# A change to a kernel

A Trainium2 kernel in raw Bass. Each change is traced through the code before it is run; then its result is given, and at the end why.

## The inputs

The reference program's inputs, by name, type and shape:

~~~text
L0_attn_hidden_states: float32 [32, 256, 128]
L0_attn_Wq: float32 [128, 128]
L0_attn_Wk: float32 [128, 128]
L0_attn_Wv: float32 [128, 128]
L0_attn_Wg: float32 [128, 128]
L0_attn_Wo: float32 [128, 128]
L0_attn_lepe_w: float32 [128, 1, 5]
L0_attn_lepe_b: float32 [128]
L0_ffn_W: float32 [128, 128]
L0_ffn_Wp: float32 [32, 128]
L0_ffn_bp: float32 [32]
L0_ffn_sim: float32 [32, 4]
L0_ffn_temp: float32 [1]
L0_ffn_Wd0: float32 [1, 128]
L0_ffn_Wu0: float32 [128, 1]
L0_ffn_Wd1: float32 [2, 128]
L0_ffn_Wu1: float32 [128, 2]
L0_ffn_Wd2: float32 [4, 128]
L0_ffn_Wu2: float32 [128, 4]
L0_ffn_Wd3: float32 [8, 128]
L0_ffn_Wu3: float32 [128, 8]
L1_attn_W: float32 [128, 384]
L1_attn_b: float32 [384]
L1_ffn_w_gate: float32 [16, 128]
L1_ffn_w1_e: float32 [16, 64, 128]
L1_ffn_w3_e: float32 [16, 64, 128]
L1_ffn_w2_e: float32 [16, 128, 64]
L1_ffn_w1_s: float32 [128, 128]
L1_ffn_w3_s: float32 [128, 128]
L1_ffn_w2_s: float32 [128, 128]
~~~

## The kernel

This version passes the check below. Parts that the changes do not touch are left out, as marked.

~~~python
from contextlib import ExitStack
import numpy as np
import concourse.bass as bass
from concourse import mybir
ALU = mybir.AluOpType
ACT = mybir.ActivationFunctionType
AX = mybir.AxisListType
F32 = mybir.dt.float32
F32R = mybir.dt.float32r
BF16 = mybir.dt.bfloat16
P = 128
SEQ = 256
TILES = 4
BLOCK = TILES * P
# ... lines 15 to 33 left out
WEIGHT_COLS = {}
CONST_COLS = {}
def _place(table, parts):
    at = 0
# ... lines 38 to 41 left out
N_WEIGHT = _place(WEIGHT_COLS, [("w1", ALLCH * P), ("w3", ALLCH * P), ("qk", 2 * P), ("g", P), ("v", P), ("base", P),
                                ("proj", PROJ), ("logit", len(RANKS)), ("down", RANK_PAD), ("cq", P), ("ck", P),
                                ("cv", P), ("gate", EXPERTS)])
W_LATE, W_SPLIT = WEIGHT_COLS["w3"][1], WEIGHT_COLS["v"][1]
W_SMALL = WEIGHT_COLS["down"][1] - WEIGHT_COLS["proj"][0]
N_CONST = _place(CONST_COLS, [("w2", ALLCH * P), ("sel_exp", CHUNKS * P), ("ident", P), ("wo", P), ("cos", BLOCK),
                              ("sin", BLOCK), ("hmask", P), ("hmask8", HEADS), ("taps", TAPS), ("tapb", 1),
                              ("bp", PROJ), ("bcq", 1), ("bck", 1), ("bcv", P), ("causal", P), ("order", len(RANKS)),
                              ("before", GROUPS * GROUPS), ("temp", 1), ("wp", P), ("sim", len(RANKS)),
                              ("bprep", P), ("ones", P), ("up", P), ("zero", TILES * EXPERTS),
                              ("carry", TILES * EXPERTS), ("half", TILES), ("neg_half", TILES), ("quarter", TILES),
                              ("inv_p", TILES), ("eps", TILES)])
C_LATE = CONST_COLS["sel_exp"][1]
LATE_LOADS = 2 + EXPERTS
# ... lines 56 to 65 stand in the diff
    return isinstance(i, int) and i < 3
def first_turn(i):
    return isinstance(i, int) and i == 0
def started(n):
    return not (isinstance(n, int) and n == 0)
def build(nc, x_dram, weight_dram, whole_dram, out_dram):
    blocks = x_dram.shape[0] // BLOCK
    turns = blocks + 4
    assert blocks % 2 == 0
    def is_last(n):
        return isinstance(n, int) and n == blocks - 1
    def live(n):
        return not isinstance(n, int) or 0 <= n < blocks
    x_view = x_dram.rearrange("(n t p) d -> n p t d", t=TILES, p=P)
    out_view = out_dram.rearrange("(n t p) d -> n p t d", t=TILES, p=P)
# ... lines 81 to 88 stand in the diff
        B0, B1 = bank[6:8]
        w_raw = sb("w_raw", [P, N_WEIGHT])
        w_hi = sb("w_hi", [P, W_SPLIT], F32R)
        w_lo = sb("w_lo", [P, W_SPLIT], F32R)
        whole = sb("whole", [P, N_CONST])
        def hi(name, a=0, b=None):
            lo_, up_ = WEIGHT_COLS[name]
            return w_hi[:, lo_ + a:(up_ if b is None else lo_ + b)]
        def lo(name, a=0, b=None):
            lo_, up_ = WEIGHT_COLS[name]
            return w_lo[:, lo_ + a:(up_ if b is None else lo_ + b)]
        def by_unit(name):
            a, b = WEIGHT_COLS[name]
            return w_raw[:, a:a + CHUNKS * P].rearrange("p (e c r) -> p c e r", e=EXPERTS, r=UNITS)
        def routed(ap):
            return ap[:, 0:CHUNKS * P].rearrange("p (c e r) -> p c e r", e=EXPERTS, r=UNITS)
        def shared(name):
            a, b = WEIGHT_COLS[name]
            return w_raw[:, a + CHUNKS * P:b]
        def const(name, parts=P):
            a, b = CONST_COLS[name]
            return whole[0:parts, a:b]
        ident = const("ident")
        mask = sb("mask", [P, 3 * P])
        spare = sb("spare", [P, 3 * P])
# ... lines 114 to 119 stand in the diff
        sim_sq = sb("sim_sq", [PROJ, 4])
        sim_n2 = sb("sim_n2", [PROJ, 4])
        sim_rn = sb("sim_rn", [PROJ, 4])
        sim_s = sb("sim_s", [PROJ, 4])
        b_logit = sb("b_logit", [P, LOGITS])
        foldT = sb("foldT", [P, 2 * P])
        m_qk = sb("m_qk", [P, P])
        r_b = sb("r_b", [P, 1])
        b_qk = sb("b_qk", [P, 1])
        w_cv = sb("w_cv", [P, CVW])
        b_cv = sb("b_cv", [P, CVW])
        x_in = sb("x_in", [P, 2, TILES, P])
        xT = [sb(f"x{k}T", [P, BLOCK]) for k in range(4)]
        x0T_hi = sb("x0T_hi", [P, BLOCK], F32R)
        x0T_lo = sb("x0T_lo", [P, BLOCK], F32R)
# ... lines 135 to 137 left out
        rope_c = sb("rope_c", [P, 2, BLOCK])
        rope_s = sb("rope_s", [P, 2, BLOCK])
        qk = sb("qk", [P, TILES, 2 * P])
        v_one = sb("v_one", [P, TILES, KV])
        gT = sb("gT", [P, BLOCK])
# ... lines 143 to 152 left out
        mixT = sb("mixT", [P, BLOCK])
        oT = sb("oT", [P, BLOCK])
        res = {k: sb(f"res{k}", [P, TILES, P]) for k in (0, 2, 3)}
        stats = [sb(f"stats{k}", [P, TILES, 6]) for k in range(4)]
        moment = [sb(f"moment{k}", [P, 8, TILES]) for k in range(4)]
        mean = [sb(f"mean{k}", [P, TILES]) for k in range(4)]
        shift = {k: sb(f"shift{k}", [P, TILES]) for k in (1, 2, 3)}
        rstd = [sb(f"rstd{k}", [P, TILES]) for k in range(4)]
# ... lines 161 to 208 left out
        count = sb("count", [P, TILES, EXPERTS])
        place = sb("place", [P, TILES, EXPERTS])
        tied = sb("tied", [P, TILES, EXPERTS])
        chosen = sb("chosen", [P, TILES, EXPERTS])
        wsel = sb("wsel", [P, TILES, EXPERTS])
        wsum = sb("wsum", [P, TILES])
        wsum_e = sb("wsum_e", [P, TILES])
        winv = sb("winv", [P, TILES])
        comb = sb("comb", [P, TILES, P])
        silu = sb("silu", [P, 2, BLOCK])
        gu = sb("gu", [P, 2, BLOCK])
        hid = sb("hid", [P, 2, BLOCK])
# ... lines 221 to 227 stand in the diff
        p_xT = [sig(f"p_x{k}T") for k in range(4)]
        a_xT = [sig(f"a_x{k}T") for k in range(4)]
        a_x0h, g_x0l, a_x3h, g_x3l = sig("a_x0h"), sig("g_x0l"), sig("a_x3h"), sig("g_x3l")
        p_qk, p_v, p_g, p_kv = sig("p_qk", 2), sig("p_v"), sig("p_g"), sig("p_kv")
        p_qT, p_vT, p_num = sig("p_qT"), sig("p_vT"), sig("p_num", SEQS)
        p_aT, p_y = sig("p_aT"), sig("p_y")
        v_rope, g_qk, a_v, a_g = sig("v_rope", 6), sig("g_qk", 2), sig("a_v"), sig("a_g")
        v_kv, a_qT, a_vT, a_tap, v_conv = sig("v_kv"), sig("a_qT"), sig("a_vT", SEQS), sig("a_tap"), sig("v_conv", TAPS - 1)
        a_mean, a_cent = sig("a_mean"), sig("a_cent", SEQS)
        v_den, v_rden, v_att = sig("v_den", SEQS), sig("v_rden"), sig("v_att", SEQS)
# ... lines 238 to 244 stand in the diff
        B_NORM2, B_LOGITS = 4, 7
        v_b, g_b, a_b, v_down, a_dnT = sig("v_b", 13), sig("g_b"), sig("a_b"), sig("v_down", len(RANKS) + 2), sig("a_dnT")
        a_small = sig("a_small")
        p_cq, p_cv, p_s, p_pT, p_av = sig("p_cq"), sig("p_cv", 2), sig("p_s", 2), sig("p_pT", 2), sig("p_av")
        a_cq, v_cv, v_max, g_max, a_exp, a_pT, v_rinv = (sig("a_cq"), sig("v_cv", 2), sig("v_max", 4), sig("g_max", 4),
                                                         sig("a_exp", 4), sig("a_pT", 2), sig("v_rinv"))
        p_fold, a_fold, v_fold = sig("p_fold"), sig("a_fold"), sig("v_fold")
        R_MASKED, R_TOP = 13, 17
        p_gate, a_ez, v_r, p_cT = sig("p_gate"), sig("a_ez"), sig("v_r", 29), sig("p_cT")
        p_G, p_U, p_w2 = sig("p_G", ALLCH), sig("p_U", ALLCH), sig("p_w2", ALLCH)
        a_silu, v_gu, v_hid = sig("a_silu", ALLCH), sig("v_gu", ALLCH), sig("v_hid", CHUNKS)
        block = ctx.enter_context(nc.Block())
        @block.sync
        def _(sp):
# ... lines 259 to 266 stand in the diff
            nc.sync.dma_start(whole[:, a + CHUNKS * P:b], whole_dram[:, a + CHUNKS * P:b]).then_inc(late_in.sem, 16)
            for e in range(EXPERTS):
                rows, cols = e * EF % P, a + e * EF // P * P
                nc.sync.dma_start(whole[e * UNITS:(e + 1) * UNITS, a:a + CHUNKS * P].rearrange("p (c d) -> p c d", d=P),
                                  whole_dram[rows:rows + EF, cols:cols + P].rearrange("(c r) d -> r c d", r=UNITS)
                                  ).then_inc(late_in.sem, 16)
            def load_after(n, half):
                sp.wait_ge(v_res[0].sem, v_res[0].at(n))
                nc.sync.dma_start(x_in[:, half], x_view[n + 2]).then_inc(x_ld[half].sem, 16)
            def store(n):
                sp.wait_ge(a_x4.sem, a_x4.at(n))
                nc.sync.dma_start(out_view[n], x4[:]).then_inc(x_st.sem, 16)
            for n in range(4):
# ... lines 280 to 286 left out
        def _(pe):
# ... lines 288 to 298 left out
            def raw(name, a=0, b=None):
                first, end = WEIGHT_COLS[name]
                return w_raw[:, first + a:(end if b is None else first + b)]
# ... lines 302 to 306 left out
            pe.wait_ge(id_in.sem, 16)
            def sim_norm():
                pe.wait_ge(v_sim.sem, 1)
                mm(B0[0:PROJ, 0:4], const("ones", PROJ)[:, 0:PROJ], sim_sq[:], start=True, stop=True).then_inc(p_sim.sem, 1)
            def sim_project():
                pe.wait_ge(v_sim.sem, 6)
                mm(B1[:, 0:4], const("wp", PROJ), sim_s[:], start=True, stop=True)
                mm(B1[:, 4:8], const("bprep", PROJ), sim_s[:], start=True, stop=True).then_inc(p_sim.sem, 1)
            def a_xT_(n, half, load):
                pe.wait_ge(x_ld[half].sem, x_ld[half].at(load))
                if started(n):
                    pe.wait_ge(v_mix.sem, v_mix.at(n - 1))
                transpose_tiles(A0, lambda t: x_in[:, half, t], ident).then_inc(p_xT[0].sem, 1)
            def a_vT_(n):
                if not started(n):
                    pe.wait_ge(setup_v.sem, 1)
                pe.wait_ge(g_x0l.sem, g_x0l.at(n))
                if started(n):
                    pe.wait_ge(v_res[0].sem, v_res[0].at(n - 1))
                mm3(A1[:], hi("v"), lo("v"), x0T_hi[:], x0T_lo[:]).then_inc(p_vT.sem, 1)
            def a_qk(n):
                for h, b in ((0, A0), (1, A1)):
                    if h == 1:
                        pe.wait_ge(a_vT.sem, a_vT.at(n))
                    for i in range(2):
                        xh, xl = tile(x0T_hi, 2 * h + i), tile(x0T_lo, 2 * h + i)
                        out = b[:, i * 2 * P:(i + 1) * 2 * P]
                        mm(out, xh, hi("qk"), start=True, stop=False)
                        mm(out, xh, lo("qk"), start=False, stop=False)
                        last = mm(out, xl, hi("qk"), start=False, stop=True)
                    last.then_inc(p_qk.sem, 1)
            def a_g_(n):
                pe.wait_ge(v_rope.sem, v_rope.at(n, 3))
                mm3(A0[:], hi("g"), lo("g"), x0T_hi[:], x0T_lo[:]).then_inc(p_g.sem, 1)
            def a_kv(n):
                if not started(n):
                    pe.wait_ge(setup_g.sem, 4)
                pe.wait_ge(g_qk.sem, g_qk.at(n))
                pe.wait_ge(a_v.sem, a_v.at(n))
                for s in range(SEQS):
                    for i in range(2):
                        last = mm(A1[:, s * SEQ:s * SEQ + KV], qk[:, 2 * s + i, P:2 * P], v_one[:, 2 * s + i, :],
                           start=i == 0, stop=i == 1)
                last.then_inc(p_kv.sem, 1)
            def a_v_(n):
                pe.wait_ge(a_cent.sem, a_cent.at(n))
                pe.wait_ge(v_rope.sem, v_rope.at(n))
                transpose_tiles(A1, lambda t: tile(v_cent, t), ident).then_inc(p_v.sem, 1)
            def a_qT_(n):
                pe.wait_ge(a_g.sem, a_g.at(n))
                pe.wait_ge(g_qk.sem, g_qk.at(n))
                transpose_tiles(A0, lambda t: qk[:, t, 0:P], ident).then_inc(p_qT.sem, 1)
# ... lines 359 to 368 left out
            def a_out(n):
                if not started(n):
                    pe.wait_ge(k_in.sem, 16)
                pe.wait_ge(g_oT.sem, g_oT.at(n))
                for t in range(TILES):
                    last = mm(tile(A1, t), tile(oT, t), const("wo"), start=True, stop=True)
                last.then_inc(p_y.sem, 1)
            def b_xT(n):
# ... lines 377 to 379 left out
                else:
                    pe.wait_ge(v_sim.sem, V_SIM)
                transpose_tiles(B0, lambda t: x1[:, t], ident).then_inc(p_xT[1].sem, 1)
            def b_small(n):
                pe.wait_ge(a_xT[1].sem, a_xT[1].at(n))
                a, b = WEIGHT_COLS["proj"][0], WEIGHT_COLS["down"][1]
                w = b - a
                for t in range(TILES):
                    last = mm(B0[:, t * w:(t + 1) * w], tile(xT[1], t), w_raw[:, a:b], start=True, stop=True)
                last.then_inc(p_small.sem, 1)
            def b_dnT(n):
                pe.wait_ge(v_down.sem, v_down.at(n))
                transpose_tiles(B0, lambda t: down_x[:, t].rearrange("p a r -> p (a r)"), ident, parts=3 * SUB).then_inc(p_dnT.sem, 1)
            def b_up(n):
                pe.wait_ge(a_dnT.sem, a_dnT.at(n))
                if started(n):
                    pe.wait_ge(a_ez.sem, a_ez.at(n - 1))
                else:
                    pe.wait_ge(a_sim.sem, 2)
                for t in range(TILES):
                    mm(tile(B1, t), tile(xT[1], t), raw("base"), start=True, stop=False)
                    last = mm(tile(B1, t), tile(downT, t), up_x[:], start=False, stop=True)
                last.then_inc(p_up.sem, 1)
            def c_xT(n):
# ... lines 404 to 410 stand in the diff
                pe.wait_ge(a_fold.sem, 1)
                pe.wait_ge(v_fold.sem, 3)
                wqT, wkT = foldT[:, 0:P], foldT[:, P:2 * P]
                mm(B1[:, 0:P], wqT, wkT, start=True, stop=True)
                mm(B1[:, P:P + 1], wkT, const("bcq"), start=True, stop=True)
                mm(B1[:, P + 1:P + 2], wqT, const("bck"), start=True, stop=True)
                mm(B1[:, P + 2:P + 3], const("ones"), b_qk[:], start=True, stop=True).then_inc(p_fold.sem, 1)
            def c_project(n):
                if not started(n):
                    pe.wait_ge(a_fold.sem, 5)
                pe.wait_ge(a_xT[2].sem, a_xT[2].at(n))
                mm(B1[:], m_qk[:], xT[2][:], start=True, stop=True).then_inc(p_cq.sem, 1)
            def c_value(n, half):
                pe.wait_ge(a_xT[2].sem, a_xT[2].at(n))
# ... lines 425 to 427 left out
                for i in range(2):
                    last = mm(b[:, i * SEQ:i * SEQ + CVW], tile(xT[2], 2 * half + i), w_cv[:], start=True, stop=True)
                last.then_inc(p_cv.sem, 1)
            def c_scores(n):
                for s, b in ((0, B0), (1, B1)):
                    pe.wait_ge(v_cv.sem, v_cv.at(n, s + 1))
                    q0, q1 = tile(cqT, 2 * s), tile(cqT, 2 * s + 1)
                    k0, k1 = tile(xT[2], 2 * s), tile(xT[2], 2 * s + 1)
# ... lines 436 to 454 left out
            def r_gate(n):
                pe.wait_ge(a_x3h.sem, a_x3h.at(n))
                for t in range(TILES):
                    last = mm(B1[:, t * EXPERTS:(t + 1) * EXPERTS], tile(xT[3], t), raw("gate"), start=True, stop=True)
# ... lines 459 to 489 left out
            def turn(i, odd, load=None):
# ... lines 491 to 499 left out
                if first_turn(i): sim_norm()
# ... lines 501 to 503 left out
                if first_turn(i): sim_project()
# ... lines 505 to 544 left out
                if first_turn(i): fold_keys()
# ... lines 546 to 548 left out
        def _(act):
# ... lines 550 to 552 left out
            def split_first():
                act.wait_ge(w_in.sem, 16)
                fn(w_hi[:, W_LATE:], w_raw[:, W_LATE:W_SPLIT], ACT.Copy).then_inc(setup_a.sem, 1)
            def sim_exp():
                act.wait_ge(v_sim.sem, 2)
                fn(escale[:], clamp_t[:], ACT.Exp).then_inc(a_sim.sem, 1)
                fn(up_x[:], const("up", 3 * SUB), ACT.Copy).then_inc(a_sim.sem, 1)
# ... lines 560 to 572 left out
            def copy_xT(n, k, b):
                act.wait_ge(p_xT[k].sem, p_xT[k].at(n))
                fn(xT[k][:], b[:], ACT.Copy).then_inc(a_xT[k].sem, 1)
            def b_layer_norm(n):
                act.wait_ge(g_ln[1].sem, g_ln[1].at(n))
                for t in range(TILES):
                    fn(x2[:, t, :], B1[:, t * P:(t + 1) * P], ACT.Identity, scale=rstd[1][:, t:t + 1],
                       bias=shift[1][:, t:t + 1]).then_inc(a_x2.sem, 1)
            def x0_hi(n):
                act.wait_ge(p_xT[0].sem, p_xT[0].at(n))
                fn(x0T_hi[:], A0[:], ACT.Copy).then_inc(a_x0h.sem, 1)
                fn(xT[0][:], A0[:], ACT.Copy).then_inc(a_xT[0].sem, 1)
# ... lines 585 to 587 left out
            def a_g_(n):
                act.wait_ge(p_g.sem, p_g.at(n))
                fn(gT[:], A0[:], ACT.Copy).then_inc(a_g.sem, 1)
# ... lines 591 to 604 left out
            def a_tap0(n):
                if not started(n):
                    act.wait_ge(k_in.sem, 16)
                    act.wait_ge(setup_g.sem, 4)
                fn(conv[:], vT[:, :, 0:SEQ], ACT.Identity, scale=const("taps")[:, 0:1],
                   bias=const("tapb")).then_inc(a_tap.sem, 1)
# ... lines 611 to 635 left out
            def c_norm(n, odd):
                act.wait_ge(g_ln[2].sem, g_ln[2].at(n))
                for t in range(TILES):
                    fn(x3[odd][:, t, :], res[2][:, t, :], ACT.Identity, scale=rstd[2][:, t:t + 1],
                       bias=shift[2][:, t:t + 1]).then_inc(a_x3.sem, 1)
            def e_norm(n):
                if is_last(n):
                    return
                act.wait_ge(g_ln[3].sem, g_ln[3].at(n))
                if started(n):
                    act.wait_ge(x_st.sem, x_st.at(n - 1))
                for t in range(TILES):
                    fn(x4[:, t, :], res[3][:, t, :], ACT.Identity, scale=rstd[3][:, t:t + 1],
                       bias=shift[3][:, t:t + 1]).then_inc(a_x4.sem, 1)
            def r_hi(n, odd):
                act.wait_ge(p_xT[3].sem, p_xT[3].at(n))
                fn(xT[3][:], B1[:], ACT.Copy).then_inc(a_xT[3].sem, 1)
# ... lines 653 to 661 left out
            def turn(i, odd):
                a, b, c, d, e = live(i), live(i - 1), live(i - 2), live(i - 3), live(i - 4)
                if a: x0_hi(i)
                if first_turn(i): split_first()
# ... lines 666 to 672 left out
                if first_turn(i): sim_exp()
# ... lines 674 to 694 left out
                if first_turn(i): fold_keys()
# ... lines 696 to 698 left out
        def _(dve):
            tt, ts, stt, red = (nc.vector.tensor_tensor, nc.vector.tensor_scalar, nc.vector.scalar_tensor_tensor,
# ... lines 701 to 704 left out
            sim = const("sim", PROJ)
            def split_first():
                dve.wait_ge(w_in.sem, 16)
                dve.wait_ge(setup_a.sem, 1)
                tt(w_lo[:, W_LATE:], w_raw[:, W_LATE:W_SPLIT], w_hi[:, W_LATE:].bitcast(F32), ALU.subtract).then_inc(setup_v.sem, 1)
            def sim_square():
                dve.wait_ge(k_in.sem, 16)
                dve.wait_ge(setup_w.sem, 3)
                tt(sim_sq[:], sim, sim, ALU.mult).then_inc(v_sim.sem, 1)
                ts(clamp_t[:], const("temp"), CLAMP_MAX, None, ALU.min).then_inc(v_sim.sem, 1)
                nc.vector.tensor_copy(mask[:].rearrange("p (a d) -> p a d", d=P)[:, 0:3:2], const("causal").unsqueeze(1).broadcast_to([P, 2, P])).then_inc(v_sim.sem, 1)
                nc.vector.tensor_copy(b_logit[:, 0:PROJ], const("bp")).then_inc(v_sim.sem, 1)
            def sim_clip():
                dve.wait_ge(p_sim.sem, 1)
                ts(sim_n2[:], B0[0:PROJ, 0:4], 1e-24, None, ALU.max).then_inc(v_sim.sem, 1)
            def sim_scale():
                dve.wait_ge(g_sim.sem, 1)
                dve.wait_ge(a_sim.sem, 1)
# ... lines 723 to 729 stand in the diff
                nc.vector.tensor_copy(b_logit[:, PROJ:LOGITS], B1[:, 4:8]).then_inc(v_sim.sem, 1)
                tt(up_x[SUB:2 * SUB], const("up")[SUB:2 * SUB], up_x[SUB:2 * SUB].bitcast(F32), ALU.subtract).then_inc(v_sim.sem, 1)
                a, b = WEIGHT_COLS["base"]
                tt(w_raw[:, a:b], w_raw[:, a:b], ident, ALU.add).then_inc(v_sim.sem, 1)
                dve.wait_ge(v_sim.sem, V_SIM)
            def split_late():
                dve.wait_ge(late_in.sem, LATE_LOADS * 16)
                dve.wait_ge(setup_a.sem, 1 + 4)
                for name in ("w1", "w3"):
                    tt(routed(lo(name)), by_unit(name), routed(hi(name).bitcast(F32)), ALU.subtract).then_inc(setup_v.sem, 1)
# ... lines 740 to 746 stand in the diff
            def heads(ap):
                return ap.rearrange("p (h d) -> p h d", d=HD)
            def tiles(ap):
                return ap.rearrange("p (t d) -> p t d", t=TILES)
            def per_tile(ap, w=4):
                return ap.unsqueeze(2).broadcast_to([P, TILES, w])
            def all_tiles(ap, w=4):
                return ap.unsqueeze(1).broadcast_to([P, TILES, w])
            def a_rope(n):
                half = HD // 2
                if not started(n):
                    dve.wait_ge(k_in.sem, 16)
                for h, b in ((0, A0), (1, A1)):
                    dve.wait_ge(p_qk.sem, p_qk.at(n, h + 1))
                    src, sin, out = heads(b[:]), heads(const("sin")), heads(rope_s[:, h])
# ... lines 762 to 767 stand in the diff
                first, end = CONST_COLS["hmask"][0], CONST_COLS["hmask8"][1]
                mask = whole[:, first:end].unsqueeze(1).broadcast_to([P, SEQS, KV])
                tt(kv_m[:], kv[:, :, 0:KV], mask, ALU.mult).then_inc(v_kv.sem, 1)
            def by_tile(b):
                return b[:].rearrange("p (t c) -> p t c", t=2)
            def a_den(n):
                for s, b in ((0, A0), (1, A1)):
                    dve.wait_ge(p_num.sem, p_num.at(n, s + 1))
                    ts(den[:, 2 * s:2 * s + 2], by_tile(b)[:, :, P:KV], float(SEQ), None, ALU.add).then_inc(v_den.sem, 1)
                dve.wait_ge(v_den.sem, v_den.at(n))
                nc.vector.reciprocal(rden[:].rearrange("p t h -> p (t h)"), den[:].rearrange("p t h -> p (t h)")).then_inc(v_rden.sem, 1)
            def a_att(n):
                dve.wait_ge(v_rden.sem, v_rden.at(n))
                for s, b in ((0, A0), (1, A1)):
# ... lines 782 to 787 stand in the diff
                dve.wait_ge(v_conv.sem, v_conv.at(n))
# ... lines 789 to 798 stand in the diff
                    ts(x1[:, t, :], res[0][:, t, :], mean[0][:, t:t + 1], rstd[0][:, t:t + 1],
                       ALU.subtract, ALU.mult).then_inc(v_x1.sem, 1)
            def a_res(n, half):
                dve.wait_ge(p_y.sem, p_y.at(n))
                tt(res[0][:], x_in[:, half], tiles(A1[:]), ALU.add).then_inc(v_res[0].sem, 1)
                norm_stats(0, n)
            def b_norm(n, part):
                bb = lambda k: dve.wait_ge(v_b.sem, v_b.at(n, k))
                if part == 0:
                    if not started(n):
                        dve.wait_ge(v_sim.sem, V_SIM)
                    dve.wait_ge(a_small.sem, a_small.at(n))
                    tt(proj_b[:], small[:, :, 0:LOGITS], all_tiles(b_logit[:], LOGITS), ALU.add).then_inc(v_b.sem, 1)
                if part == 1:
                    bb(1)
                    tt(proj_sq[:], proj_b[:, :, 0:PROJ], proj_b[:, :, 0:PROJ], ALU.mult).then_inc(v_b.sem, 1)
                    bb(2)
                    red(proj_n2[:], proj_sq[:], AX.X, ALU.add).then_inc(v_b.sem, 1)
                    bb(3)
                    ts(proj_n2c[:], proj_n2[:], 1e-24, None, ALU.max).then_inc(v_b.sem, 1)
            def b_logits(n):
                bb = lambda k: dve.wait_ge(v_b.sem, v_b.at(n, k))
                dve.wait_ge(g_b.sem, g_b.at(n))
                tt(lg[:], proj_b[:, :, PROJ:LOGITS], per_tile(proj_rn[:]), ALU.mult).then_inc(v_b.sem, 1)
# ... lines 823 to 825 left out
                tt(lg_s[:], lg[:], per_tile(lg_max[:]), ALU.subtract).then_inc(v_b.sem, 1)
            def b_first(n):
                bb = lambda k: dve.wait_ge(v_b.sem, v_b.at(n, k))
                bb(7)
                stt(cand[:], lg_s[:], 0.0, all_tiles(const("order")), ALU.is_equal, ALU.mult).then_inc(v_b.sem, 1)
# ... lines 831 to 834 left out
            def b_weigh(n):
                bb = lambda k: dve.wait_ge(v_b.sem, v_b.at(n, k))
                dve.wait_ge(a_b.sem, a_b.at(n))
                red(lg_sum[:], lg_e[:], AX.X, ALU.add).then_inc(v_b.sem, 1)
# ... lines 839 to 841 left out
                tt(ret[:], first[:], per_tile(lw_max[:]), ALU.mult).then_inc(v_b.sem, 1)
                bb(13)
                at = 0
                for e, k in enumerate(RANKS):
                    tt(down_m[:, :, at:at + k], small[:, :, PROJ + 4 + at:PROJ + 4 + at + k],
                       ret[:, :, e:e + 1].broadcast_to([P, TILES, k]), ALU.mult).then_inc(v_down.sem, 1)
# ... lines 848 to 852 left out
                tt(down_x[:, :, 2, 0:RANK_SUM], down_m[:], down_x[:, :, 0, 0:RANK_SUM], ALU.subtract).then_inc(v_down.sem, 1)
            def conv_tap(n, j):
                taps = const("taps")
# ... lines 856 to 859 left out
                stt(conv[:], vT[:, :, j:j + SEQ], taps[:, j:j + 1], conv[:], ALU.mult, ALU.add).then_inc(v_conv.sem, 1)
            def r_groups(r, part):
# ... lines 862 to 869 left out
                if part == 0:
                    dve.wait_ge(a_ez.sem, a_ez.at(r))
                    ts(ez1[:], ez[:], 1.0, None, ALU.add).then_inc(v_r.sem, 1)
# ... lines 873 to 875 left out
                if part == 2:
                    rr(2)
                    tt(pair_sum[:], two[:, :, 0], two[:, :, 1], ALU.add).then_inc(v_r.sem, 1)
                    tt(pair_hi[:], two[:, :, 0], two[:, :, 1], ALU.max).then_inc(v_r.sem, 1)
                if part == 3:
# ... lines 881 to 883 left out
                    tt(cross[:], hh[:, :, 0], hh[:, :, 1], ALU.add).then_inc(v_r.sem, 1)
                if part == 4:
# ... lines 886 to 888 left out
                    tt(g_diff[:], gscore[:].unsqueeze(2).broadcast_to(spread), gscore[:].unsqueeze(3).broadcast_to(spread),
                       ALU.subtract).then_inc(v_r.sem, 1)
                    rr(8)
                    stt(groups(g_tie[:]), groups(g_diff[:]), 0.0, all_tiles(const("before"), GROUPS * GROUPS),
                        ALU.is_equal, ALU.mult).then_inc(v_r.sem, 1)
                    rr(9)
                    stt(g_beat[:], g_diff[:], 0.0, g_tie[:], ALU.is_gt, ALU.add).then_inc(v_r.sem, 1)
                    rr(10)
                    red(g_rank[:], g_beat[:], AX.X, ALU.add).then_inc(v_r.sem, 1)
                    rr(11)
                    ts(penalty[:], g_rank[:], 1.5, -3.0, ALU.is_gt, ALU.mult).then_inc(v_r.sem, 1)
                    rr(12)
                    tt(by_group(masked[:]), by_group(score[:]),
                       penalty[:].rearrange("p t g -> p (t g)").unsqueeze(2).broadcast_to([P, TILES * GROUPS, EXPERTS // GROUPS]),
                       ALU.add).then_inc(v_r.sem, 1)
            def b_res(n):
# ... lines 905 to 910 stand in the diff
                    for i, (a, w) in enumerate(((0, P), (P, 2 * P))):
                        nc.vector.tensor_tensor_reduce(neg_s[:, s, a:a + w], b[:, a:a + w], mask[:, a:a + w], -1.0, LARGE,
                                                       ALU.add, ALU.min, top_s[:, 2 * s + i:2 * s + i + 1]).then_inc(v_max.sem, 1)
            def c_value(n, half):
                if not started(n):
                    dve.wait_ge(a_fold.sem, 5)
                dve.wait_ge(p_cv.sem, p_cv.at(n, half + 1))
                tt(cv[:, 2 * half:2 * half + 2], by_tile(B1 if half else B0)[:, :, 0:CVW],
                   b_cv[:].unsqueeze(1).broadcast_to([P, 2, CVW]), ALU.add).then_inc(v_cv.sem, 1)
            def c_res(n):
                dve.wait_ge(a_exp.sem, a_exp.at(n))
                nc.vector.reciprocal(row_inv[:], row_sum[:]).then_inc(v_rinv.sem, 1)
                dve.wait_ge(v_rinv.sem, v_rinv.at(n))
                dve.wait_ge(p_av.sem, p_av.at(n))
                for t in range(TILES):
                    stt(res[2][:, t, :], B1[:, t * P:(t + 1) * P], row_inv[:, t:t + 1], x2[:, t, :],
                        ALU.mult, ALU.add).then_inc(v_res[2].sem, 1)
                norm_stats(2, n)
            def r_combine(n):
# ... lines 930 to 940 left out
                red(n_above[:], above[:], AX.X, ALU.add).then_inc(v_r.sem, 1)
                rr(R_TOP + 2)
                nc.vector.tensor_tensor_scan(flat(count[:]), const("carry"), flat(equal[:]), 0.0,
                                             ALU.mult, ALU.add).then_inc(v_r.sem, 1)
                rr(R_TOP + 4)
                tt(place[:], count[:], per_tile(n_above[:], EXPERTS), ALU.add).then_inc(v_r.sem, 1)
                rr(R_TOP + 5)
                stt(tied[:], place[:], 4.5, equal[:], ALU.is_lt, ALU.mult).then_inc(v_r.sem, 1)
                rr(R_TOP + 6)
                tt(chosen[:], tied[:], above[:], ALU.add).then_inc(v_r.sem, 1)
                rr(R_TOP + 7)
                tt(wsel[:], chosen[:], score[:], ALU.mult).then_inc(v_r.sem, 1)
                rr(R_TOP + 8)
                red(wsum[:], wsel[:], AX.X, ALU.add).then_inc(v_r.sem, 1)
                rr(R_TOP + 9)
                ts(wsum_e[:], wsum[:], 1e-6, None, ALU.add).then_inc(v_r.sem, 1)
# ... lines 957 to 960 left out
                tt(comb[:].rearrange("p t (e r) -> p t e r", r=UNITS), wsel[:].unsqueeze(3).broadcast_to(each),
                   winv[:].unsqueeze(2).unsqueeze(3).broadcast_to(each), ALU.mult).then_inc(v_r.sem, 1)
            def d_gu(n, c):
                dve.wait_ge(a_silu.sem, a_silu.at(n, c + 1))
                dve.wait_ge(p_U.sem, p_U.at(n, c + 1))
                if c < CHUNKS:
                    tt(gu[:, c % 2], silu[:, c % 2], UB[:], ALU.mult).then_inc(v_gu.sem, 1)
                else:
                    dve.wait_ge(p_w2.sem, p_w2.at(n, c - 1))
                    tt(hid[:, c % 2], silu[:, c % 2], UB[:], ALU.mult).then_inc(v_gu.sem, 1)
            def d_hid(n, c):
# ... lines 972 to 975 left out
                tt(hid[:, c % 2], gu[:, c % 2], CB[:], ALU.mult).then_inc(v_hid.sem, 1)
            def d_last(n, odd):
                dve.wait_ge(a_x4.sem, a_x4.at(n - 1))
                dve.wait_ge(p_w2.sem, p_w2.at(n))
                tt(res[3][:], x3[odd][:], tiles(YB[:]), ALU.add).then_inc(v_res[3].sem, 1)
                norm_stats(3, n)
                dve.wait_ge(v_st[3].sem, v_st[3].at(n))
                for t in range(TILES):
                    nc.vector.bn_aggr(last_mv[:, t, :], stats[3][:, t, :]).then_inc(v_fin.sem, 1)
                dve.wait_ge(v_fin.sem, TILES)
                tt(last_var[:], last_mv[:, :, 1], const("eps"), ALU.add).then_inc(v_fin.sem, 1)
                dve.wait_ge(g_ln[3].sem, g_ln[3].at(n - 1) + 1)
                dve.wait_ge(x_st.sem, x_st.at(n - 1))
                for t in range(TILES):
                    ts(x4[:, t, :], res[3][:, t, :], last_mv[:, t, 0:1], last_rstd[:, t:t + 1],
                       ALU.subtract, ALU.mult).then_inc(a_x4.sem, 1)
            def d_res(n, odd):
                if is_last(n):
                    d_last(n, odd)
                    return
                if started(n):
                    dve.wait_ge(a_x4.sem, a_x4.at(n - 1))
                dve.wait_ge(p_w2.sem, p_w2.at(n))
                tt(res[3][:], x3[odd][:], tiles(YB[:]), ALU.add).then_inc(v_res[3].sem, 1)
                norm_stats(3, n)
            def turn(i, odd):
                a, b, c, d, e = live(i), live(i - 1), live(i - 2), live(i - 3), live(i - 4)
                if c: c_max(i - 2)
                if d: d_gu(i - 3, 0)
                if d: d_hid(i - 3, 0)
                if e: d_res(i - 4, odd)
# ... lines 1007 to 1012 stand in the diff
                if first_turn(i): sim_place()
                if c: c_res(i - 2)
                if d: d_gu(i - 3, 1)
                if b: b_norm(i - 1, 0)
                if d: d_hid(i - 3, 1)
                if a: conv_tap(i, 1)
                if d: d_gu(i - 3, 2)
                if b: b_norm(i - 1, 1)
                if a: a_kv(i)
                if d: d_hid(i - 3, 2)
                if a: conv_tap(i, 2)
                if d: d_gu(i - 3, 3)
                if b: b_logits(i - 1)
                if b: b_first(i - 1)
                if d: d_hid(i - 3, 3)
                if d: d_gu(i - 3, 4)
                if a: conv_tap(i, 3)
                if b: b_weigh(i - 1)
                if a: a_den(i)
                if a: a_att(i)
                if a: conv_tap(i, 4)
                if c: r_groups(i - 2, 0)
                if d: d_hid(i - 3, 4)
# ... lines 1036 to 1041 stand in the diff
                if d: d_hid(i - 3, 5)
                if d: d_gu(i - 3, 6)
                if d: d_hid(i - 3, 6)
                if a: a_res(i, odd)
                if d: d_gu(i - 3, 7)
                if d: d_hid(i - 3, 7)
                if c: r_groups(i - 2, 4)
                if d: d_gu(i - 3, 8)
                if c: r_combine(i - 2)
                if b: c_value(i - 1, 0)
                if second(i): split_late()
                if b: c_value(i - 1, 1)
                if first_turn(i): fold_bias()
            for i in range(turns):
                turn(i, i % 2)
        @block.gpsimd
        def _(pool):
            tt = nc.gpsimd.tensor_tensor
            nc.gpsimd.memset(v_one[:, :, P:KV], 1.0).then_inc(setup_g.sem, 1)
            nc.gpsimd.memset(vT[:, :, 0:2], 0.0).then_inc(setup_g.sem, 1)
            nc.gpsimd.memset(vT[:, :, SEQ + 2:SEQ + 4], 0.0).then_inc(setup_g.sem, 1)
            nc.gpsimd.memset(conv[:], 0.0).then_inc(setup_g.sem, 1)
            def sim_power():
# ... lines 1065 to 1075 stand in the diff
            def ln_of(k, n):
                if k == 3 and is_last(n):
# ... lines 1078 to 1085 stand in the diff
                    tt(out, in0, in1, op).then_inc(g_ln[k].sem, 1)
                    count[0] += 1
                    if chained:
                        pool.wait_ge(g_ln[k].sem, g_ln[k].at(n, count[0]))
                put(m[:, 0], st[:, :, 1], st[:, :, 4], ALU.add, False)
                put(m[:, 1], st[:, :, 1], st[:, :, 4], ALU.subtract, False)
                put(m[:, 2], st[:, :, 2], st[:, :, 5], ALU.add)
                put(mean[k][:], m[:, 0], const("half" if k == 0 else "neg_half"), ALU.mult, False)
                put(m[:, 3], m[:, 1], m[:, 1], ALU.mult, False)
                put(m[:, 4], m[:, 2], const("inv_p"), ALU.mult)
                put(m[:, 5], m[:, 3], const("quarter"), ALU.mult, False)
                put(m[:, 6], m[:, 4], const("eps"), ALU.add)
                put(m[:, 7], m[:, 5], m[:, 6], ALU.add)
                put(rstd[k][:], m[:, 7], const("neg_half"), ALU.pow, k > 0)
                if k > 0:
                    put(shift[k][:], mean[k][:], rstd[k][:], ALU.mult, False)
            def c_shift(n):
                for s in range(SEQS):
                    pair, row = slice(2 * s, 2 * s + 2), cv[:, 2 * s:2 * s + 2, P]
                    pool.wait_ge(v_max.sem, v_max.at(n, 2 * s + 2))
                    pool.wait_ge(v_cv.sem, v_cv.at(n, s + 1))
                    tt(top_l[:, pair], row, top_s[:, pair], ALU.subtract).then_inc(g_max.sem, 1)
                    pool.wait_ge(g_max.sem, g_max.at(n, 2 * s + 1))
                    tt(neg_max[:, pair], row, top_l[:, pair], ALU.subtract).then_inc(g_max.sem, 1)
            def b_norm(n):
# ... lines 1111 to 1116 stand in the diff
            def x3_lo(n, odd):
                pool.wait_ge(a_xT[3].sem, a_xT[3].at(n))
                pool.wait_ge(a_x3h.sem, a_x3h.at(n))
                tt(x3T_lo[odd][:], xT[3][:], x3T_hi[odd][:].bitcast(F32), ALU.subtract).then_inc(g_x3l.sem, 1)
            def turn(i, odd):
                a, b, c, d, e = live(i), live(i - 1), live(i - 2), live(i - 3), live(i - 4)
                if a: x0_lo(i)
                if c: c_shift(i - 2)
                if a: a_rope(i)
                if first_turn(i): sim_power()
                if c: ln_of(2, i - 2)
                if b: b_norm(i - 1)
                if e: ln_of(3, i - 4)
# ... lines 1130 to 1135 left out
def _constants():
# ... lines 1137 to 1151 left out
    c["before"] = np.tile((g[None, :] < g[:, None]).reshape(1, -1), (P, 1))
# ... lines 1153 to 1156 left out
    for name, value in (("zero", 0.0), ("half", 0.5), ("neg_half", -0.5), ("quarter", 0.25), ("inv_p", 1.0 / P),
                        ("eps", EPS)):
# ... lines 1159 to 1167 left out
def kernel(**inputs):
# ... lines 1169 to 1180 left out
    weight = {
        "qk": np.concatenate([w["L0_attn_Wq"], w["L0_attn_Wk"]], axis=0).T, "v": w["L0_attn_Wv"].T, "g": w["L0_attn_Wg"].T,
# ... lines 1183 to 1206 left out
~~~

## The check

Each version is built for the chip and then run in the instruction-level simulator with its race detector on. The run must end, and the outputs must be finite and agree with the reference within bounds. A version can fail by a data race, a semaphore race, a deadlock, NaN or inf, wrong values, a read of memory that it has not written, or a refusal by the build. The simulator fills memory that was never written with NaN and refuses most reads of bytes that still belong to an earlier tile.

## Change 1, to the kernel above

~~~diff
--- before.py
+++ after.py
@@ -56,10 +56,10 @@
 def n_is(n, least):
     return not isinstance(n, int) or n >= least
 class Signal:
-    def __init__(self, sem, per):
-        self.sem, self.per = sem, per
+    def __init__(self, sem, per, less=0):
+        self.sem, self.per, self.less = sem, per, less
     def at(self, n, k=None):
-        return n * self.per + (self.per if k is None else k)
+        return n * self.per + (self.per if k is None else k) - self.less
 def second(i):
     return isinstance(i, int) and i == 1
 def early(i):
@@ -81,8 +81,8 @@
     with ExitStack() as ctx:
         def sb(name, shape, dt=F32):
             return ctx.enter_context(nc.sbuf_tensor(name, shape, dt))
-        def sig(name, per=1):
-            return Signal(ctx.enter_context(nc.semaphore(name)), per)
+        def sig(name, per=1, less=0):
+            return Signal(ctx.enter_context(nc.semaphore(name)), per, less)
         bank = [ctx.enter_context(nc.psum_tensor(f"bank{i}", [P, BLOCK], F32)) for i in range(8)]
         GB, UB, CB, YB = bank[0:4]
         A0, A1 = bank[4:6]
@@ -114,6 +114,7 @@
         early_exp = sb("early_exp", [P, 1])
         last_mv, last_rstd = sb("last_mv", [P, TILES, 2]), sb("last_rstd", [P, TILES])
         last_var = sb("last_var", [P, TILES])
+        first_mv = [sb(f"first_mv{k}", [P, TILES, 2]) for k in range(3)]
         neg_s = sb("neg_s", [P, SEQS, 3 * P])
         clamp_t = sb("clamp_t", [P, 1])
         escale = sb("escale", [P, 1])
@@ -221,7 +222,7 @@
         w_in, k_in, late_in, x_st = sig("w_in"), sig("k_in"), sig("late_in"), sig("x_st", 16)
         x_ld = [sig(f"x_ld{i}", 16) for i in range(2)]
         setup_v, setup_a, setup_g = sig("setup_v"), sig("setup_a"), sig("setup_g")
-        p_sim, v_sim, a_sim, g_sim, id_in = sig("p_sim"), sig("v_sim"), sig("a_sim"), sig("g_sim"), sig("id_in")
+        p_sim, v_sim, a_sim, g_sim, id_in, w_next = sig("p_sim"), sig("v_sim"), sig("a_sim"), sig("g_sim"), sig("id_in"), sig("w_next")
         V_SIM = 10
         v_fin = sig("v_fin")
         setup_w = sig("setup_w")
@@ -238,7 +239,8 @@
         v_mix, g_oT = sig("v_mix", SEQS), sig("g_oT")
         v_res = {k: sig(f"v_res{k}", TILES if k == 2 else 1) for k in (0, 2, 3)}
         v_st = [sig(f"v_st{k}", TILES) for k in range(4)]
-        g_ln = [sig(f"g_ln{k}", 10 if k == 0 else 11) for k in range(4)]
+        g_ln = [sig(f"g_ln{k}", 10 if k == 0 else 11, 0 if k == 3 else 9) for k in range(4)]
+        v_mv = [sig(f"v_mv{k}") for k in range(3)]
         v_x1, a_x2, a_x3 = sig("v_x1", TILES), sig("a_x2", TILES), sig("a_x3", TILES)
         a_x4 = sig("a_x4", TILES)
         p_small, p_dnT, p_up = sig("p_small"), sig("p_dnT"), sig("p_up")
@@ -259,8 +261,9 @@
             i, j = CONST_COLS["ident"]
             nc.sync.dma_start(whole[:, i:j], whole_dram[:, i:j]).then_inc(id_in.sem, 16)
             nc.sync.dma_start(x_in[:, 0], x_view[0]).then_inc(x_ld[0].sem, 16)
-            nc.sync.dma_start(w_raw[:, W_LATE:], weight_dram[:, W_LATE:]).then_inc(w_in.sem, 16)
+            nc.sync.dma_start(w_raw[:, W_LATE:W_SPLIT], weight_dram[:, W_LATE:W_SPLIT]).then_inc(w_in.sem, 16)
             nc.sync.dma_start(whole[:, j:], whole_dram[:, j:]).then_inc(k_in.sem, 16)
+            nc.sync.dma_start(w_raw[:, W_SPLIT:], weight_dram[:, W_SPLIT:]).then_inc(w_next.sem, 16)
             nc.sync.dma_start(x_in[:, 1], x_view[1]).then_inc(x_ld[1].sem, 16)
             nc.sync.dma_start(w_raw[:, 0:W_LATE], weight_dram[:, 0:W_LATE]).then_inc(late_in.sem, 16)
             a, b = CONST_COLS["w2"]
@@ -404,7 +407,7 @@
                 pe.wait_ge(a_x2.sem, a_x2.at(n))
                 transpose_tiles(B0, lambda t: x2[:, t], ident).then_inc(p_xT[2].sem, 1)
             def fold_keys():
-                pe.wait_ge(w_in.sem, 16)
+                pe.wait_ge(w_next.sem, 16)
                 pe.wait_ge(v_sim.sem, V_SIM)
                 nc.tensor.transpose(B0[:, 0:P], raw("cq"), ident)
                 nc.tensor.transpose(B0[:, P:2 * P], raw("ck"), ident).then_inc(p_fold.sem, 1)
@@ -723,7 +726,7 @@
                 stt(sim_s[:], sim, escale[0:PROJ, 0:1], sim_rn[:], ALU.mult, ALU.mult).then_inc(v_sim.sem, 1)
             def sim_place():
                 dve.wait_ge(p_sim.sem, 2)
-                dve.wait_ge(w_in.sem, 16)
+                dve.wait_ge(w_next.sem, 16)
                 dve.wait_ge(a_sim.sem, 2)
                 a, b = WEIGHT_COLS["logit"]
                 nc.vector.tensor_copy(w_raw[:, a:b], B1[:, 0:4]).then_inc(v_sim.sem, 1)
@@ -740,7 +743,7 @@
                     tt(lo(name, CHUNKS * P), shared(name), hi(name, CHUNKS * P).bitcast(F32), ALU.subtract).then_inc(setup_v.sem, 1)
             def fold_bias():
                 dve.wait_ge(k_in.sem, 16)
-                dve.wait_ge(w_in.sem, 16)
+                dve.wait_ge(w_next.sem, 16)
                 tt(b_qk[:], const("bcq"), const("bck"), ALU.mult).then_inc(v_fold.sem, 1)
                 nc.vector.tensor_copy(w_cv[:, 0:P], w_raw[:, WEIGHT_COLS["cv"][0]:WEIGHT_COLS["cv"][1]]).then_inc(v_fold.sem, 1)
                 nc.vector.tensor_copy(b_cv[:, 0:P], const("bcv")).then_inc(v_fold.sem, 1)
@@ -762,6 +765,10 @@
                     tt(rope_c[:, h], b[:], const("cos"), ALU.mult).then_inc(v_rope.sem, 1)
                     tt(out[:, :, 0:half], src[:, :, half:HD], sin[:, :, 0:half], ALU.mult).then_inc(v_rope.sem, 1)
                     tt(out[:, :, half:HD], src[:, :, 0:half], sin[:, :, half:HD], ALU.mult).then_inc(v_rope.sem, 1)
+                    if not started(n):
+                        dve.wait_ge(v_rope.sem, v_rope.at(n, 3 * h + 3))
+                        tt(qk[:, 2 * h:2 * h + 2, :].rearrange("p t d -> p (t d)"), rope_c[:, h], rope_s[:, h],
+                           ALU.add).then_inc(g_qk.sem, 1)
             def a_kv(n):
                 dve.wait_ge(p_kv.sem, p_kv.at(n))
                 kv = A1[:].rearrange("p (s c) -> p s c", s=SEQS)
@@ -782,6 +789,14 @@
                     each = rden[:, 2 * s:2 * s + 2].unsqueeze(3).broadcast_to([P, 2, HEADS, HD])
                     tt(att[:, 2 * s:2 * s + 2].rearrange("p t (h d) -> p t h d", d=HD),
                        by_tile(b)[:, :, 0:P].rearrange("p t (h d) -> p t h d", d=HD), each, ALU.mult).then_inc(v_att.sem, 1)
+            def first_lo():
+                dve.wait_ge(a_x0h.sem, a_x0h.at(0))
+                dve.wait_ge(a_xT[0].sem, a_xT[0].at(0))
+                tt(x0T_lo[:], xT[0][:], x0T_hi[:].bitcast(F32), ALU.subtract).then_inc(g_x0l.sem, 1)
+            def first_gate():
+                dve.wait_ge(v_mix.sem, v_mix.at(0))
+                dve.wait_ge(a_g.sem, a_g.at(0))
+                tt(oT[:], mixT[:], gT[:], ALU.mult).then_inc(g_oT.sem, 1)
             def a_mix(n):
                 dve.wait_ge(p_aT.sem, p_aT.at(n))
                 dve.wait_ge(a_mean.sem, a_mean.at(n))
@@ -789,10 +804,21 @@
                 for s in range(SEQS):
                     stt(mixT[:, s * SEQ:(s + 1) * SEQ], A0[:, s * SEQ:(s + 1) * SEQ], neg_mean[:, s:s + 1], conv[:, s],
                         ALU.subtract, ALU.add).then_inc(v_mix.sem, 1)
+            def first_moments(k):
+                dve.wait_ge(v_st[k].sem, v_st[k].at(0))
+                for t in range(TILES):
+                    nc.vector.bn_aggr(first_mv[k][:, t, :], stats[k][:, t, :]).then_inc(v_mv[k].sem, 1)
+                dve.wait_ge(v_mv[k].sem, TILES)
+                tt(moment[k][:, 7], first_mv[k][:, :, 1], const("eps"), ALU.add).then_inc(v_mv[k].sem, 1)
+                ts(mean[k][:], first_mv[k][:, :, 0], 1.0 if k == 0 else -1.0, None, ALU.mult).then_inc(v_mv[k].sem, 1)
+                if k == 0:
+                    dve.wait_ge(v_mv[k].sem, TILES + 2)
             def norm_stats(k, n):
                 dve.wait_ge(v_res[k].sem, v_res[k].at(n))
                 for t in range(TILES):
                     nc.vector.bn_stats(stats[k][:, t, :], res[k][:, t, :]).then_inc(v_st[k].sem, 1)
+                if k < 3 and not started(n):
+                    first_moments(k)
             def a_layer_norm(n):
                 dve.wait_ge(g_ln[0].sem, g_ln[0].at(n))
                 for t in range(TILES):
@@ -905,6 +931,8 @@
                 dve.wait_ge(p_up.sem, p_up.at(n))
                 for t in range(TILES):
                     nc.vector.bn_stats(stats[1][:, t, :], B1[:, t * P:(t + 1) * P]).then_inc(v_st[1].sem, 1)
+                if not started(n):
+                    first_moments(1)
             def c_max(n):
                 for s, b in ((0, B0), (1, B1)):
                     dve.wait_ge(p_s.sem, p_s.at(n, s + 1))
@@ -1007,6 +1035,7 @@
                 if b: a_layer_norm(i - 1)
                 if first_turn(i): split_first()
                 if a: a_rope(i)
+                if first_turn(i): first_lo()
                 if first_turn(i): sim_square()
                 if first_turn(i): sim_clip()
                 if first_turn(i): sim_scale()
@@ -1036,6 +1065,7 @@
                 if c: r_groups(i - 2, 1)
                 if c: r_groups(i - 2, 2)
                 if a: a_mix(i)
+                if first_turn(i): first_gate()
                 if c: r_groups(i - 2, 3)
                 if d: d_gu(i - 3, 5)
                 if b: b_res(i - 1)
@@ -1065,11 +1095,15 @@
                 pool.wait_ge(v_sim.sem, 5)
                 tt(sim_rn[:], sim_n2[:], const("neg_half", PROJ), ALU.pow).then_inc(g_sim.sem, 1)
             def a_rope(n):
+                if not started(n):
+                    return
                 for h in range(2):
                     pool.wait_ge(v_rope.sem, v_rope.at(n, 3 * h + 3))
                     tt(qk[:, 2 * h:2 * h + 2, :].rearrange("p t d -> p (t d)"), rope_c[:, h], rope_s[:, h],
                        ALU.add).then_inc(g_qk.sem, 1)
             def a_gate(n):
+                if not started(n):
+                    return
                 pool.wait_ge(v_mix.sem, v_mix.at(n))
                 pool.wait_ge(a_g.sem, a_g.at(n))
                 tt(oT[:], mixT[:], gT[:], ALU.mult).then_inc(g_oT.sem, 1)
@@ -1078,8 +1112,13 @@
                     pool.wait_ge(v_fin.sem, TILES + 1)
                     tt(last_rstd[:], last_var[:], const("neg_half"), ALU.pow).then_inc(g_ln[3].sem, 1)
                     return
-                if k == 0 and not started(n):
-                    pool.wait_ge(k_in.sem, 16)
+                if k < 3 and not started(n):
+                    pool.wait_ge(v_mv[k].sem, TILES + 2)
+                    tt(rstd[k][:], moment[k][:, 7], const("neg_half"), ALU.pow).then_inc(g_ln[k].sem, 1)
+                    if k > 0:
+                        pool.wait_ge(g_ln[k].sem, g_ln[k].at(n, 10))
+                        tt(shift[k][:], mean[k][:], rstd[k][:], ALU.mult).then_inc(g_ln[k].sem, 1)
+                    return
                 pool.wait_ge(v_st[k].sem, v_st[k].at(n))
                 count, m, st = [0], moment[k], stats[k]
                 def put(out, in0, in1, op, chained=True):
@@ -1111,6 +1150,8 @@
                 pool.wait_ge(v_b.sem, v_b.at(n, B_NORM2))
                 tt(proj_rn[:], proj_n2c[:], const("neg_half"), ALU.pow).then_inc(g_b.sem, 1)
             def x0_lo(n):
+                if not started(n):
+                    return
                 pool.wait_ge(a_x0h.sem, a_x0h.at(n))
                 pool.wait_ge(a_xT[0].sem, a_xT[0].at(n))
                 tt(x0T_lo[:], xT[0][:], x0T_hi[:].bitcast(F32), ALU.subtract).then_inc(g_x0l.sem, 1)
~~~

### Trace

1. Hunks in order.
 - `Signal` and `sig` gain `less`, subtracted in `at`.
 - New SBUF `first_mv`, three of [P, TILES, 2].
 - New semaphore `w_next`.
 - `g_ln[0..2]` get `less` 9, and `v_mv` (three semaphores) is added.
 - The `w_raw[:, W_LATE:]` load is split at `W_SPLIT`; its second part signals `w_next`.
 - The waits in PE `fold_keys` and DVE `sim_place` and `fold_bias` move to `w_next`.
 - DVE `a_rope` does the `qk` add for n = 0 (`rope_c`, `rope_s`, `qk`, `g_qk`).
 - New DVE functions are `first_lo` (`x0T_lo`, `g_x0l`), `first_gate` (`oT`, `g_oT`) and `first_moments` (`first_mv`, `moment`, `mean`, `v_mv`).
 - `norm_stats` and `b_res` call `first_moments`.
 - The DVE `turn` calls `first_lo` after `a_rope` and `first_gate` after `a_mix`.
 - Pool `a_rope`, `a_gate` and `x0_lo` return at n = 0, and `ln_of` takes a short path there.

2. Signal arithmetic. For k = 0, `per` is 10 and `less` is 9, so at(0) = 1, at(1) = 11, at(2) = 21. Pool increments once at n = 0 (the `pow`), then ten times per block, giving 1, 11, 21. The chained wait at n = 1, count 1, is 10 + 1 - 9 = 2, which is the value after that put. For k = 1 and 2, at(0) = 2 and at(1) = 13. Block 0 gives `pow` and `shift`, and the inner wait `at(n, 10)` = 1 follows the `pow`. Block 1 adds eleven, giving 13. For k = 3, `less` is 0, so `g_ln[3].at(n - 1) + 1` is unchanged. All counts agree.

3. Split weight load. Does any reader of the late columns run on `w_in` alone? `W_SPLIT` is the end of "v", so "qk", "g" and "v" remain under `w_in`, and both `split_first` functions read only `W_LATE:W_SPLIT`. "logit" and "base" are touched in `sim_place`, after `w_next`. PE `b_small` reads "proj" to "down" after `b_xT`, whose first pass waits `v_sim` at `V_SIM` = 10, reached only after `sim_place` passed `w_next`. "cq" and "ck" wait for `w_next` in `fold_keys`, "cv" in `fold_bias`. "gate" is read in `r_gate` on PE, where block 0's x3 data depend on the folded weights, behind `fold_keys`. Each load has its own semaphore and waits for 16, the full count the Trainium skill's DMA page requires. This closes on those waits.

4. The `qk` add on DVE. Three increments of `v_rope` precede it for h = 0, and `v_rope.at(0, 3)` = 3 covers all three writers; for h = 1 the value is 6. The wait matters, since the Trainium skill's VectorE page says the DRAIN alone does not make a same-engine read-after-write safe. All operands are SBUF fp32 starting at partition 0. `g_qk` reaches 2, which PE `a_kv(0)` waits for. Pool's first increment is at n = 1 after `v_rope` reaches 9, which needs `p_qk` from `a_qk(1)`, behind PE's wait on `g_qk` in block 0. Different engines increment it, but in order.

5. `first_lo`. Who supplies `x0T_lo` for block 0, and when? Pool's `x0_lo` now begins `if not started(n): return`, so for n = 0 it neither writes `x0T_lo` nor increments `g_x0l`. The only printed increment for block 0 is DVE's `tt(x0T_lo[:], xT[0][:], x0T_hi[:].bitcast(F32), ALU.subtract).then_inc(g_x0l.sem, 1)`. Its own inputs `a_x0h` and `a_xT[0]` come from ACT `x0_hi(0)`, which needs only `p_xT[0]`, so those waits can be met.

6. Place in the DVE stream for turn 0. `c`, `d`, `e` and `b` are false. The printed start of the turn is `split_first()`, `if a: a_rope(i)`, `if first_turn(i): first_lo()`, `sim_square()`. `split_first` waits `w_in` 16 and `setup_a` 1, both reachable: ACT issues `x0_hi(0)` and then its `split_first`. Then `a_rope(0)` waits `k_in` 16 and `p_qk.at(0, 1)` = 0·2 + 1 = 1. Until that wait passes, `first_lo` is not reached, because one engine executes its own stream in order.

7. What does `p_qk` = 1 need? PE increments it in `a_qk(0)` after the h = 0 products, which read `xl = tile(x0T_lo, ...)`. `a_qk` prints no wait on `g_x0l`; that wait is in `a_vT_(n)`: `pe.wait_ge(g_x0l.sem, g_x0l.at(n))`, for n = 0 the value 1. The PE turn order is left out, so both orders are tested.
 - If `a_vT_(0)` precedes `a_qk(0)`, PE stops at `g_x0l` >= 1, and `p_qk` stays 0. DVE stops in `a_rope(0)` at `p_qk` >= 1. `first_lo` stands behind it.
 - If `a_qk(0)` came first, its h = 1 pass waits `a_vT.at(0)` = 2, the evacuation of the `A1` result that `a_vT_(0)` signals with `p_vT`. PE would then be waiting for a product issued later in its own stream, in the earlier version too. That order is excluded, since the earlier version passes.

8. Could anything else release the cycle? `g_x0l` is incremented in Pool `x0_lo` and DVE `first_lo` only, in the lines printed. Pool's turn 0 calls `x0_lo(0)`, which returns, and `a_rope(0)`, which also returns. Pool `x0_lo(1)` waits `a_x0h.at(1)` = 2, which needs `p_xT[0]` of block 1; in PE's `a_xT_(1)` that waits `v_mix.at(0)`, which DVE signals in `a_mix(0)`, behind `a_rope(0)`. So block 1 cannot supply the missing increment. The cycle is DVE `a_rope(0)` on `p_qk`, PE `a_vT_(0)` on `g_x0l`, DVE `first_lo` behind `a_rope(0)`. It does not depend on timing. Before the change, Pool, a separate stream, performed this subtraction and the cycle did not exist.

9. `first_gate`, briefly. It stands after `a_mix(0)` and waits `v_mix.at(0)` = 2, from the two `stt` just ahead, and `a_g.at(0)`, from ACT after `p_g`. PE's `a_g_(0)` waits `v_rope.at(0, 3)`, from earlier in DVE's stream. No cycle of its own. `a_res(0)` is later and waits `p_y`, which needs `g_oT`; that order is right.

10. `first_moments`. It waits `v_st[k].at(0)` = 4, makes four `bn_aggr` writes, waits `v_mv` 4, then makes two more writes, for 6. Pool waits `TILES + 2` = 6 before its `pow`, so variance plus eps and the mean are written. Mean is positive for k = 0, as `a_layer_norm`'s subtraction needs, and negative for the others, as `shift` needs. The removed Pool `k_in` wait is covered: `v_mv[0]` at 6 follows DVE's wait for `k_in`. For k = 0 the DVE waits for 6, so its own later read of `mean[0]` is covered. This closes.

11. Forecast. Counts, splits and moments hold. The certain fault is in the first turn: `first_lo` is placed after the `a_rope(0)` that needs its result through PE. The streams stop before any output is stored, on every schedule, so a deadlock is the forecast.

Verdict before the run: it deadlocks (chance of passing: 3 in 100).

### Result

The version deadlocked.

~~~text
DeadlockException: Deadlock detected!
simulate(): machine quiescent with 60 timeline(s) still parked — deadlock:
  core 0 I-151: parked on SemWait { wait: SyncWait { sync_type: semaphore, id: 126, ant_name: Some("g_x0l"), wait_mode: sem_ge_imm, wait_value: Some(1), wait_reg: None }, receive_overhead_ns: 29 }
~~~

## Trying a fix

Steps 6 to 8 found this fault. The printed wait, `g_x0l` at least 1, is PE's in `a_vT_(0)`; one of 60 parked timelines is shown. The repair must put `first_lo` ahead of DVE's `a_rope(0)`; its inputs come from ACT alone.

~~~diff
--- before.py
+++ after.py
@@ -1035,6 +1035,6 @@
                 if b: a_layer_norm(i - 1)
                 if first_turn(i): split_first()
+                if first_turn(i): first_lo()
                 if a: a_rope(i)
-                if first_turn(i): first_lo()
                 if first_turn(i): sim_square()
                 if first_turn(i): sim_clip()
~~~

`first_lo` now waits only on `a_x0h` and `a_xT[0]`, both signalled by ACT's `x0_hi(0)`, so `g_x0l` reaches 1 before DVE waits on `p_qk`. The swap changes no count and no space. The deadlock may have hidden a second fault in the handovers of `g_qk` and `g_oT`, in `first_moments` or in the split load; their printed waits hold, so passing is likely. Chance of passing: 88 in 100.

The patched version passed the check.

The pass confirms that putting `first_lo` ahead of `a_rope(0)` cures the deadlock; no hunk was tested alone, and the patched version was not run on a chip. The swap gives up no part of the change and adds no order that `a_rope(0)` did not already need through PE. By the printed waits, `first_lo` could also stand ahead of DVE's `split_first`. The try puts two things too strictly: `first_lo` has to be issued only ahead of the wait on `p_qk` inside `a_rope(0)`, and `g_x0l` need not reach 1 before DVE comes to that wait, since the increment does not depend on it.

## Why change 1 failed

An in-order stream cannot reach an increment that stands behind a wait which needs it. The rule comes from the code, together with the Trainium skill: its PSUM page calls VectorE's queue strict FIFO, and its hang page lists unsatisfiable semaphore waits as a cause. Before the change, Pool's own stream made the subtraction ahead of its first wait on `v_rope`. A chip would hang too; not run.

The trace in hindsight. Step 8 decided it, closing the cycle that steps 5 to 7 traced. One detail of step 2 is false: the first two `put` calls pass `False`, so no chained wait exists at count 1. The first is at count 3, with value 10 + 3 - 9 = 4 at n = 1 for k = 0, which also agrees with the increments, so its conclusion stands. Step 7 rested on the left-out PE turn order and settled it by inference: with `a_qk(0)` first, its wait on `a_vT.at(0)` = 2 would have blocked the earlier, passing kernel as well. The message agrees with that, since the `g_x0l` wait at 1 is parked. The patched version keeps the split load, the `g_ln` counts and `first_moments`, so the simulator met no fault there on its run.

To carry over. When work moves from one engine's stream to another's, check that the new place precedes every wait in that stream which, directly or through other engines, needs the moved instruction's increment, and that the moved instruction's own waits need nothing that stands behind it there.
